# A change to a kernel

A Trainium2 kernel in raw Bass. Each change is traced through the code before it is run; then its result is given, and at the end why.

## The inputs

From the reference program:

~~~python
kernel_name = 'mk_adaln_d1_jaxref_r4_31f03b'
_drawn_inputs = setup_inputs
def setup_inputs(seed: int=0):
    np.random.seed(seed)
    _w = jnp.asarray
    def _L0_attn_setup():
        import jax, jax.numpy as jnp
        import numpy as np
        B, S, D = (8, 2048, 256)
        MIN_RAD, MAX_RAD = (0.9, 0.999)
        def _a_param_init(key, d):
            unif = jax.random.uniform(key, (d,))
            a = 0.5 * jnp.log(unif * (MAX_RAD ** 2 - MIN_RAD ** 2) + MIN_RAD ** 2)
            return jnp.log(jnp.exp(-a) - 1.0)
        key = jax.random.key(seed)
        ks = jax.random.split(key, 6)
        s = 1.0 / np.sqrt(D)
        return {'x': jax.random.normal(ks[0], (B, S, D), jnp.float32), 'W_in': jax.random.normal(ks[1], (D, D), jnp.float32) * s, 'b_in': jnp.zeros((D,), jnp.float32), 'W_gx': jax.random.normal(ks[2], (D, D), jnp.float32) * s, 'b_gx': jnp.zeros((D,), jnp.float32), 'W_ga': jax.random.normal(ks[3], (D, D), jnp.float32) * s, 'b_ga': jnp.zeros((D,), jnp.float32), 'a_param': _a_param_init(ks[4], D), 'W_out': jax.random.normal(ks[5], (D, D), jnp.float32) * s, 'b_out': jnp.zeros((D,), jnp.float32)}
    _L0_attn_in = _L0_attn_setup()
    def _L0_ffn_setup():
        import jax, jax.numpy as jnp
        import numpy as np
        N, T, D = (4, 1024, 256)
        NUM_EXPERTS = 8
        EXPERT_CAP = 2.0
        MLP_RATIO = 4
        HIDDEN = MLP_RATIO * D
        key = jax.random.key(seed)
        k1, k2, k3, k4 = jax.random.split(key, 4)
        x = jax.random.normal(k1, (N, T, D), dtype=jnp.float32)
        gate_w = jax.random.truncated_normal(k2, -2.0, 2.0, (D, NUM_EXPERTS), dtype=jnp.float32) * 0.02
        w1 = jax.random.normal(k3, (NUM_EXPERTS, D, HIDDEN), dtype=jnp.float32) * 0.02
        w2 = jax.random.normal(k4, (NUM_EXPERTS, HIDDEN, D), dtype=jnp.float32) * 0.02
        return {'x': x, 'gate_w': gate_w, 'w1': w1, 'w2': w2}
    _L0_ffn_in = _L0_ffn_setup()
    _L0_c = _w((lambda *s: np.random.randn(*s).astype(np.float32) * 0.05)(4, 256))
    _L0_wmod = _w((lambda *s: np.random.randn(*s).astype(np.float32) * 0.05)(256, 6 * 256) * 256 ** (-0.5))
    _d = {'L0_attn_x': _L0_attn_in['x'], 'L0_attn_W_in': _L0_attn_in['W_in'], 'L0_attn_b_in': _L0_attn_in['b_in'], 'L0_attn_W_gx': _L0_attn_in['W_gx'], 'L0_attn_b_gx': _L0_attn_in['b_gx'], 'L0_attn_W_ga': _L0_attn_in['W_ga'], 'L0_attn_b_ga': _L0_attn_in['b_ga'], 'L0_attn_a_param': _L0_attn_in['a_param'], 'L0_attn_W_out': _L0_attn_in['W_out'], 'L0_attn_b_out': _L0_attn_in['b_out'], 'L0_ffn_gate_w': _L0_ffn_in['gate_w'], 'L0_ffn_w1': _L0_ffn_in['w1'], 'L0_ffn_w2': _L0_ffn_in['w2'], 'L0_c': _L0_c, 'L0_wmod': _L0_wmod}
    _x0 = _d['L0_attn_x']
    _d['L0_attn_x'] = jax.random.normal(jax.random.fold_in(jax.random.key(seed), 1), (4, 2048, 256), dtype=_x0.dtype)
    del _x0
    return _d
def setup_inputs(seed=0):
    import zlib
    import numpy as np
    out = dict(_drawn_inputs(seed))
    spreads = {'L0_attn_b_in': (0.0, 0.1),
     'L0_attn_b_gx': (0.0, 0.8),
     'L0_attn_b_ga': (0.0, 0.8),
     'L0_attn_b_out': (0.0, 0.342)}
    factors = {'L0_ffn_gate_w': 8.0, 'L0_ffn_w1': 8.0, 'L0_ffn_w2': 8.0}
    for name, (base, spread) in spreads.items():
        noise = np.random.default_rng([zlib.crc32(name.encode()), seed]).standard_normal(out[name].shape)
        drawn = base * np.exp(spread * noise) if base else spread * noise
        out[name] = jnp.asarray(drawn.astype(out[name].dtype))
    for name, factor in factors.items():
        out[name] = (out[name] * factor).astype(out[name].dtype)
    return out
~~~

## The kernel

This version passes the check below. Parts that the changes do not touch are left out, as marked.

~~~python
from contextlib import ExitStack
import concourse.bass as bass
from concourse import mybir
F32 = mybir.dt.float32
F32R = mybir.dt.float32r
BF16 = mybir.dt.bfloat16
I32 = mybir.dt.int32
ALU = mybir.AluOpType
ACT = mybir.ActivationFunctionType
AX = mybir.AxisListType
P = 128
EPS = 1e-5
# ... lines 13 to 16 left out
class Nth:
    def __init__(self, i, n, span):
        self.i, self.n, self.span = i, n, span
    def count(self, per, k=0):
        v = per * self.n + k
        return v if self.i is None else (per * self.span) * self.i + v
    def turn(self, slots, per=16):
        v = per * (self.n // slots + 1)
        return v if self.i is None else (per * self.span // slots) * self.i + v
    def block(self, size):
        v = self.n // size
        return v if self.i is None else (self.span // size) * self.i + v
    def has(self, back):
        return self.i is not None or self.n >= back
def adaln_kernel(nc, x, W_in, b_in, W_gx, b_gx, W_ga, b_ga, a_param, W_out, b_out, gate_w, w1, w2, c, wmod, out):
    B, S, D = x.shape
    E, _, H = w1.shape
    KD = D // P
    KH = H // P
    TOK = B * S
    GT = 512
    TT = GT // P
    NG = TOK // GT
    GB = S // GT
    ST = S // P
    CAPK = CAP * S // E
    CT = CAPK // P
    NMOD = 6
# ... lines 45 to 51 stand in the diff
    def rows(dram, first):
        return dram[bass.ds(first, GT), :].rearrange("(t p) d -> p t d", p=P)
    def runs(dram, first):
        return dram[bass.ds(first, GT), :].rearrange("(p t) d -> p t d", p=P)
    keep = ExitStack()
    with keep:
        def sbk(name, shape, dt=F32):
            return keep.enter_context(nc.sbuf_tensor(name, shape, dt))
        def sem(name):
            return keep.enter_context(nc.semaphore(name))
        held = [sem(f"waited_{n}") for n in ("pool", "act", "dve", "sp", "pe")]
        psum = [keep.enter_context(nc.psum_tensor(f"psum{n}", [P, 2, 512], F32)) for n in range(4)]
        ident = sbk("ident", [P, P])
        gb_bc = sbk("gb_bc", [P, B, D])
        cb1 = sbk("cb1", [P, B, KD])
        sbc = sbk("sbc", [P, B, KD])
        scores = sbk("scores", [P, B, ST, E])
        PB = B // 2
        w_raw = sbk("w_raw", [P, 4 * H])
        w1_raw = w_raw[:, 0:KD * H].rearrange("p (k h) -> p k h", k=KD)
        w2_raw = w_raw[:, KD * H:2 * KD * H].rearrange("p (k d) -> p k d", k=KH)
        w1_v = w1.rearrange("e (k p) h -> e p k h", p=P)
        w2_v = w2.rearrange("e (k p) d -> e p k d", p=P)
        scratch = sbk("scratch", [P, 4 * GB * D])
        slot_lo_f = sbk("slot_lo_f", [P, B, ST, E])
        slot_hi_f = sbk("slot_hi_f", [P, B, ST, E])
        rel = sbk("rel", [P, P], I32)
        rel7 = sbk("rel7", [P, P], I32)
# ... lines 80 to 83 left out
        c4 = sbk("c4", [P, CT])
# ... lines 85 to 124 left out
        class Choice:
# ... lines 126 to 156 left out
            def decide(self, n):
# ... lines 158 to 160 left out
                dve.tensor_scalar(flip[:], psR[:, COUNTS_AT:COUNTS_AT + PB], float(CAPK), float(bit), ALU.is_lt,
                                  ALU.mult).then_inc(q_bit[p], 1)
# ... lines 163 to 239 left out
        ZEROS = 8
# ... lines 241 to 296 left out
        x1 = [sbr(f"x1_{n}", [P, TT, D]) for n in range(2)]
# ... lines 298 to 308 left out
        s_w = {n: sem(f"W_{n}_loaded") for n in ("in", "gx", "ga", "out", "gate")}
# ... lines 310 to 362 left out
        r_x1s = [sem(f"x1_stored{n}") for n in range(2)]
# ... lines 364 to 371 left out
        def stages(s):
            return [g if 0 <= g < NG else None for g in (s, s - 1, s - 2, s - 3, s - 4)]
        with nc.Block() as block:
            @block.sync
            def _(sp):
                def load_x(g):
                    if g >= XR:
                        sp.wait_ge(r_x1, g - XR + 1)
                    sp.dma_start(x_buf[g % XR][:], rows(x_rows, g * GT)).then_inc(r_x[g % XR], 16)
# ... lines 381 to 393 left out
                acc_flat = [t.rearrange("(p r) d -> p (r d)", p=P) for t in acc_dram]
                for s in range(1, LAST + 1):
                    _, _, _, d, _ = stages(s)
                    if s + 1 < NG:
# ... lines 398 to 406 left out
                    if 3 <= s < 3 + ZEROS:
                        if s == 3:
                            sp.wait_ge(s_one, 1)
                        half, part = divmod(s - 3, ZEROS // 2)
# ... lines 411 to 417 stand in the diff
                        store_probs(sp, 0)
                sp.wait_ge(s_zero, 16 * ZEROS)
                sp.wait_ge(f_first, 32)
                sp.wait_ge(q_pz[0], 16)
                for n in range(2):
                    sp.wait_ge(r_x1s[n], 16 * (NG // 2))
                    sp.wait_ge(r_z2s[n], 16 * (NG // 2))
            @block.gpsimd
            def _(pool):
# ... lines 427 to 433 left out
                def rstd(g, var, ve, rs, known, used, steps):
# ... lines 435 to 437 left out
                    pool.tensor_scalar(ve[:], var, EPS, None, ALU.add).then_inc(steps, 1)
# ... lines 439 to 441 left out
                for s in range(LAST + 1):
                    a, _, _, d, _ = stages(s)
                    if s == 3:
# ... lines 445 to 451 left out
                        pool.iota(c4[:], [[1, CT]], base=0, channel_multiplier=0,
# ... lines 453 to 459 left out
            def _(act):
# ... lines 461 to 464 left out
                act.dma_start(G_raw[:], gate_w.rearrange("(k p) n -> p k n", p=P)).then_inc(s_w["gate"], 16)
                act.dma_start(bout_bc[:], b_out.rearrange("(o n) -> o n", o=1).to_broadcast([P, D])).then_inc(s_bo, 16)
# ... lines 467 to 469 left out
                act.activation(Wu[0][:], W_raw["in"][:], ACT.Copy).then_inc(s_hi, 1)
                act.wait_ge(s_abs, 2)
                act.activation(ap["exp"][:], ap["abs"][:], ACT.Exp, scale=-1.0).then_inc(s_exp, 1)
# ... lines 473 to 476 left out
                for n, (ps, W) in enumerate(((psA, Wa), (psX, Wx))):
                    act.wait_ge(s_wp, n + 1)
                    act.activation(W[0][:], ps[:, :, 0:D], ACT.Copy).then_inc(s_hi, 1)
# ... lines 480 to 487 left out
                def keep_z2T(g):
# ... lines 489 to 491 left out
                    act.activation(z2T[:], psX[:], ACT.Copy).then_inc(r_z2T, 1)
                def hi_h(g):
# ... lines 494 to 496 left out
                    act.activation(hT[0][:], hs[g % 2][:], ACT.Copy).then_inc(r_hh, 1)
                def gate_a(g):
# ... lines 499 to 509 left out
                    for m in range(KD):
                        ins = act.activation(a2_t[g % 2][:, m, :], ta[:, m, :], ACT.Exp, bias=decay2[:, m:m + 1],
                                             scale=decay2[:, m:m + 1])
# ... lines 513 to 515 left out
                    for m in range(KD):
                        ins = act.activation(a_t[g % 2][:, m, :], ta[:, m, :], ACT.Exp, bias=decay[:, m:m + 1],
                                             scale=decay[:, m:m + 1])
# ... lines 519 to 526 left out
                def scale(g):
# ... lines 528 to 530 left out
                    act.activation(sc_t[:], a2_t[g % 2][:], ACT.Sqrt, bias=quarter[:, 0:1], scale=0.25).then_inc(r_sc, 1)
# ... lines 532 to 548 left out
            def _(dve):
                done = [0]
                def step(ins):
                    ins.then_inc(s_abs, 1)
                    done[0] += 1
                    dve.wait_ge(s_abs, done[0])
# ... lines 555 to 585 left out
                def gated_u(g):
# ... lines 587 to 598 left out
                    dve.scalar_tensor_tensor(out=b_t[:], in0=tx[g % 2][:], scalar=1.0, in1=p_t[:],
                                             op0=ALU.add, op1=ALU.mult).then_inc(r_b, 1)
# ... lines 601 to 617 left out
                def residual(g):
                    dve.wait_ge(r_O, g + 1)
                    if g >= 2:
                        dve.wait_ge(r_x1s[g % 2], 16 * (g // 2))
                        dve.wait_ge(r_z2, g - 1)
                    dve.tensor_tensor(x1[g % 2][:], O_tok, x_buf[g % XR][:], ALU.add).then_inc(r_x1, 1)
# ... lines 624 to 634 left out
                def clip(g):
                    dve.wait_ge(r_a2, g + 1)
                    dve.tensor_scalar(a2_t[g % 2][:], a2_t[g % 2][:], 1.0, -1.0, ALU.min, ALU.mult).then_inc(r_m, 1)
                def keep_scores(g):
# ... lines 639 to 641 left out
                    dve.tensor_tensor(scores[:, b, TT * q:TT * (q + 1), :], S_tok,
                                      sb_bc[:, b:b + 1, :].to_broadcast([P, TT, E]), ALU.add).then_inc(r_se, 1)
# ... lines 644 to 646 left out
                def signed(ps, out, steps, n):
                    dve.wait_ge(s_row, n)
                    dve.tensor_scalar(g_sign[:], ps, 0.0, 2.0, ALU.is_ge, ALU.mult).then_inc(steps, 1)
                    dve.tensor_scalar(g_mag[:], ps, -1.0, MOD_MIN, ALU.mult, ALU.max).then_inc(steps, 1)
# ... lines 651 to 653 left out
                    dve.scalar_tensor_tensor(out=out[:], in0=g_sign[:], scalar=-1.0, in1=g_mag[:],
                                             op0=ALU.add, op1=ALU.mult).then_inc(steps, 1)
                    dve.wait_ge(steps, 4)
                def scale_w_out(b):
                    if b >= 2:
                        dve.wait_ge(r_O, GB * (b - 1))
                    dve.tensor_tensor(Wout_f[:], W_raw["out"][:], ga_bc[:, b:b + 1, :].to_broadcast([P, KD, D]),
                                      ALU.mult).then_inc(s_wo, 1)
# ... lines 662 to 667 left out
                def setup_first():
                    dve.wait_ge(s_silu, 1)
                    dve.tensor_copy(spread[:], silu_c[:].unsqueeze(3).to_broadcast([P, KD, B, P])).then_inc(s_spr, 1)
# ... lines 671 to 690 left out
                    step(dve.scalar_tensor_tensor(out=ap["sp"][:], in0=bcol["a"][:], scalar=0.0, in1=ap["l1"][:],
                                                  op0=ALU.max, op1=ALU.add))
                    step(dve.tensor_scalar(decay[:], ap["sp"][:], -GATE_C / 2, None, ALU.mult))
                    step(dve.tensor_scalar(decay2[:], ap["sp"][:], -GATE_C, None, ALU.mult))
# ... lines 695 to 700 left out
                    dve.tensor_scalar(ca1[:], cols[:, 1], 1.0, None, ALU.add).then_inc(s_kept, 1)
                def setup_biases():
                    dve.wait_ge(s_mod, 2)
                    dve.tensor_tensor(bias_u[:], psO[:, 1, 0:KD * B].rearrange("p (m b) -> p b m", m=KD),
                                      bcol["in"][:].unsqueeze(1).to_broadcast([P, B, KD]), ALU.add).then_inc(s_bu, 1)
                    dve.wait_ge(s_bp, 1)
                    for n, (half, out) in enumerate(((half_bga, half_ba), (half_bgx, half_bx))):
                        at = psO[:, 1, 16 * (n + 1):16 * (n + 1) + KD * B].rearrange("p (m b) -> p b m", m=KD)
                        dve.scalar_tensor_tensor(out=out[:], in0=at, scalar=0.5,
                                                 in1=half[:].unsqueeze(1).to_broadcast([P, B, KD]),
                                                 op0=ALU.mult, op1=ALU.add).then_inc(s_bg, 1)
# ... lines 712 to 714 left out
                    dve.tensor_scalar(cb1[:], cols[:, 1], 1.0, None, ALU.add).then_inc(s_kept, 1)
                def setup_scores():
                    dve.wait_ge(s_kept, 4)
                    dve.wait_ge(s_row, 2)
                    dve.tensor_copy(spread[:], sbc[:].rearrange("p b k -> p k b").unsqueeze(3)
                                    .to_broadcast([P, KD, B, P])).then_inc(s_sbs, 1)
                    dve.wait_ge(s_w["gate"], 16)
# ... lines 722 to 726 left out
                    dve.tensor_copy(sb_bc[:], psT[:, 1, 0:B * E].rearrange("p (b e) -> p b e", e=E)).then_inc(s_gw, 1)
                def setup_out():
                    signed(psO[:].rearrange("p h (q d) -> p (h q) d", d=D), ga_bc, s_ga, 1)
                    dve.wait_ge(s_bo, 16)
                    dve.tensor_tensor(g_mag[:], ga_bc[:], bout_bc[:].unsqueeze(1).to_broadcast([P, B, D]), ALU.mult).then_inc(s_ga, 1)
# ... lines 732 to 743 left out
                def choice_constants():
                    dve.wait_ge(q_con, 6)
                    dve.tensor_scalar(rel7[:], rel[:], E - 1, None, ALU.bitwise_and).then_inc(q_conv, 1)
# ... lines 747 to 749 left out
                    dve.scalar_tensor_tensor(out=before_e[:], in0=rel[:], scalar=float(P), in1=same_e[:],
                                             op0=ALU.is_gt, op1=ALU.mult).then_inc(q_conv, 1)
# ... lines 752 to 759 left out
                for s in range(1, LAST + 1):
                    a, c_, r_, d, e_ = stages(s)
                    n = rounds_in(s)
                    if s == PAIR_AT:
                        dve.wait_ge(s_zero, 16 * ZEROS)
                        dve.wait_ge(r_se, 2 * GB)
# ... lines 766 to 814 left out
            def _(pe):
# ... lines 816 to 831 left out
                def on_all_partitions(out_, part):
                    for b in range(B):
                        for k in range(KD):
                            last = pe.matmul(out_[:, b // 2, (b % 2) * D:(b % 2 + 1) * D], spread[:, k, b, :],
                                             wmod_sb[:, k, part * D:(part + 1) * D], start=(k == 0), stop=(k == KD - 1))
                    last.then_inc(s_row, 1)
# ... lines 838 to 880 left out
                def setup_scores():
                    pe.wait_ge(s_sbs, 1)
                    pe.wait_ge(s_w["gate"], 16)
# ... lines 884 to 893 left out
                for s in range(1, LAST + 1):
# ... lines 895 to 911 left out
                    if e_ is not None:
                        pe.wait_ge(r_z2, e_ + 1)
                        pe.wait_ge(r_tx, min(s - 1, NG))
                        turned(psX, z2[e_ % 2]).then_inc(r_T2, 1)
                    if d is not None:
                        pe.wait_ge(r_hl, d + 1)
                        pe.wait_ge(s_wo, 3 * (d // GB) + 3)
# ... lines 919 to 945 left out
                    if e_ is not None:
# ... lines 947 to 949 left out
                        pe.wait_ge(r_lo, min(s, NG))
                        if e_ >= 1:
                            pe.wait_ge(r_se, e_)
                        for t in range(TT):
                            for k in range(KD):
                                ins = pe.matmul(S_tok[:, t, :], z2T[:, k, t * P:(t + 1) * P], Gb[:, e_ // GB, k, :],
# ... lines 956 to 958 left out
                    if c_ is not None:
# ... lines 960 to 980 left out
        def sbf(name, shape, dt=F32):
            return moe.enter_context(nc.sbuf_tensor(name, shape, dt))
        VALS = 2
        LOADS = (0, 1, 2, 3, 0, 1, 4, 5, 6, 7)
# ... lines 985 to 998 stand in the diff
            return [(n, q) for n in range(1, NL) for q in range(4) if SPLIT_IN[n][q] == u]
        for n in range(2, NL):
            assert all(SPLIT_IN[n][q] > LAST_OF[n - 2] + q // 2 for q in range(4)) and SPLIT_IN[n][3] < FIRST_OF[n]
        w1_s = [[sbf(f"w1_{n}{q}", [P, KD, H], F32R) for q in range(2)] for n in range(2)]
        w2_s = [[sbf(f"w2_{n}{q}", [P, KH, D], F32R) for q in range(2)] for n in range(2)]
        oh = [sbf(f"oh{n}", [P, ST, CT], BF16) for n in range(2)]
        idx_cur = [sbf(f"idx_cur{n}", [P, CT], I32) for n in range(4)]
        g_cur = [sbf(f"g_cur{n}", [P, CT, 1]) for n in range(2)]
        slot_u = [sbf(f"slot_u{n}", [P, ST, 1]) for n in range(2)]
        vals_u = [sbf(f"vals_u{n}", [P, ST, VALS, CT], BF16) for n in range(2)]
        place = [sbf(f"place{n}", [P, ST, P], BF16) for n in range(2)]
        lists = [sbf(f"lists{n}", [P, VALS, CT]) for n in range(2)]
        rows_in = [sbf(f"rows_in{n}", [P, CT, D + E]) for n in range(2)]
        xf = sbf("xf", [P, KD, CAPK])
        xT = [sbf(f"xT{q}", [P, KD, CAPK], F32R) for q in range(2)]
        HF = 4
        hf = [sbf(f"hf{n}", [P, CAPK]) for n in range(HF)]
        hidT = [sbf(f"hidT{q}", [P, KH, CAPK], F32R) for q in range(2)]
        rows_y = [sbf(f"rows_y{n}", [P, CT, D]) for n in range(2)]
        def quarter_of(w_s, q):
            raw, parts, half = (w1_raw, w1_s[w_s], q) if q < 2 else (w2_raw, w2_s[w_s], q - 2)
            return raw, parts, slice(half, half + 1) if q < 2 else slice(half * KH // 2, (half + 1) * KH // 2)
# ... lines 1021 to 1026 left out
        f_lm = sem("list_in_psum")
        f_lc = sem("list_copied")
        f_idx = sem("idx_cur_ready")
        f_g = sem("g_cur_ready")
        f_in = [sem(f"rows_gathered{n}") for n in range(2)]
        f_T = sem("rows_turned")
# ... lines 1033 to 1035 left out
        f_H = sem("hidden_in_psum")
        f_hf = sem("hidden_ready")
        f_hh = sem("hidT_hi_ready")
        f_hl = sem("hidT_lo_ready")
# ... lines 1040 to 1045 stand in the diff
                 + [sbf(f"res_t{n}", [P, TT, D])[:] for n in range(2)])
        SA, SR = len(acc_t), len(res_t)
        acc16 = [sbf(f"acc16_{n}", [P, TT, D], BF16) for n in range(GB)]
        AHEAD_A, AHEAD_R = SA, SR - 1
# ... lines 1050 to 1077 stand in the diff
        assert PER_STEP * (CHOSEN_IN - 1) == BITS and UNITS[CHOSEN_IN + LISTED][1] >= PB
        def list_psum(u):
            return psY[:, 0, 8 * u:8 * u + VALS * CT] if u < LISTED else psT[:, 0, 0:VALS * CT]
        def rounds_in(u):
            return [(u - 1) * PER_STEP + j for j in range(PER_STEP)] if 1 <= u < CHOSEN_IN else [None] * PER_STEP
        with nc.Block() as block:
            @block.sync
            def _(sp):
                store_probs(sp, 1)
                for n in range(1, NL):
                    if n == 1:
                        sp.wait_ge(f_w0, 4)
                    sp.wait_ge(f_ws, 8 * (n - 1) + 4)
                    sp.dma_start(w1_raw[:], w1_v[LOADS[n]]).then_inc(f_w1, 16)
                    sp.wait_ge(f_ws, 8 * (n - 1) + 8)
# ... lines 1093 to 1106 stand in the diff
                for k in range(AHEAD_R):
                    load_x1(k)
                for k in range(AHEAD_A):
                    load_acc(k)
                for k in range(NG):
                    sp.wait_ge(o_r, k + 1)
# ... lines 1113 to 1123 stand in the diff
            def _(pool):
                def fetch(u):
                    pool.wait_ge(f_idx, u + 1)
                    if u >= 2:
                        pool.wait_ge(f_T, u - 1)
                        pool.wait_ge(f_g, u - 1)
                    if UNITS[u][1] >= PB:
                        pool.wait_ge(q_pz[1], 16)
                    pool.sem_inc(held[0], 1)
                    for t in range(CT):
                        pool.indirect_dma_start(rows_in[u % 2][:, t, :], None, z_dram[UNITS[u][1] // PB],
                                                bass.IndirectOffsetOnAxis(ap=idx_cur[u % 4][:, t:t + 1], axis=0))\
# ... lines 1136 to 1163 stand in the diff
                    b = UNITS[u][1]
                    act.wait_ge(f_T, u + 1)
                    if u >= 1:
                        act.wait_ge(f_x, u)
                    for k in range(KD):
                        ins = act.activation(xf[:, k, :], psT[:, k, :], ACT.Identity, bias=sbc[:, b, k:k + 1],
                                             scale=cb1[:, b, k:k + 1])
                    ins.then_inc(f_xf, 1)
                    act.wait_ge(f_xf, u + 1)
                    if u >= 1:
                        act.wait_ge(f_H, KH * u)
# ... lines 1175 to 1192 stand in the diff
                    raw, parts, at = quarter_of(0, q)
                    act.activation(parts[0][:, at, :], raw[:, at, :], ACT.Copy).then_inc(f_w0, 1)
                for u in range(NU):
                    turned_rows(u)
                    if u >= 1:
                        weigh(u - 1)
                    for m in range(KH):
                        act.wait_ge(f_H, KH * u + m + 1)
                        if KH * u + m + 1 > HF:
                            act.wait_ge(f_hl, KH * u + m + 1 - HF)
                        act.activation(hf[m % HF][:], H_bank[m % 4], ACT.Gelu_apprx_tanh).then_inc(f_hf, 1)
                        act.wait_ge(f_hf, KH * u + m + 1)
                        if m == 0 and u >= 1:
                            act.wait_ge(f_Y, 2 * u)
                        act.activation(hidT[0][:, m, :], hf[m % HF][:], ACT.Copy).then_inc(f_hh, 1)
                        k = along(u, m)
# ... lines 1209 to 1216 stand in the diff
                def split_chunk(n, q):
                    raw, parts, at = quarter_of(n % 2, q)
                    dve.wait_ge(f_w1 if q < 2 else f_w2, 16 * n)
                    if n >= 2 and q < 2:
                        dve.wait_ge(f_H, KH * (LAST_OF[n - 2] + 1))
                    elif n >= 2:
                        dve.wait_ge(f_Y, 2 * (LAST_OF[n - 2] + 1))
# ... lines 1224 to 1232 left out
                def slots_of(u):
                    n, b, e = u % 2, UNITS[u][1], LOADS[UNITS[u][0]]
                    if u >= 2:
                        dve.wait_ge(f_lm, u - 1)
                    dve.tensor_copy(slot_u[n][:], slot_lo_f[:, b, :, e:e + 1]).then_inc(f_se, 1)
                    dve.tensor_tensor(oh[n][:], slot_hi_f[:, b, :, e:e + 1].to_broadcast([P, ST, CT]),
                                      c4[:].unsqueeze(1).to_broadcast([P, ST, CT]), ALU.is_equal).then_inc(f_se, 1)
                    dve.wait_ge(f_se, 3 * u + 2)
                    dve.tensor_tensor(vals_u[n][:], oh[n][:].unsqueeze(2).to_broadcast([P, ST, VALS, CT]),
                                      tv[:, b * ST:(b + 1) * ST, :].unsqueeze(3).to_broadcast([P, ST, VALS, CT]),
                                      ALU.mult).then_inc(f_se, 1)
                    dve.wait_ge(f_se, 3 * u + 3)
                def places_of(u, half):
                    n = u % 2
                    for t in range(half * ST // 2, (half + 1) * ST // 2):
                        ins = dve.tensor_scalar(place[n][:, t, :], row_id[:], slot_u[n][:, t, 0:1], None, ALU.is_equal)
                    ins.then_inc(f_pl, 1)
                def keep_list(u):
                    n = u % 2
                    dve.wait_ge(f_lm, u + 1)
                    dve.tensor_copy(lists[n][:], list_psum(u).rearrange("p (v c) -> p v c", v=VALS)).then_inc(f_lc, 1)
                    dve.wait_ge(f_lc, u + 1)
                    if u >= 4:
# ... lines 1256 to 1266 stand in the diff
                        dve.wait_ge(f_H, KH * u)
                    dve.tensor_tensor(xT[1][:], xf[:], xT[0][:].bitcast(F32), ALU.subtract).then_inc(f_x, 1)
                def keep_gates(u):
                    e = LOADS[UNITS[u][0]]
                    dve.wait_ge(f_T, u + 1)
                    if u >= 2:
                        dve.wait_ge(f_y, 2 * u - 2)
                    dve.tensor_copy(g_cur[u % 2][:], rows_in[u % 2][:, :, D + e:D + e + 1]).then_inc(f_g, 1)
                def lo(u, m):
                    dve.wait_ge(f_hh, KH * u + m + 1)
                    dve.tensor_tensor(hidT[1][:, m, :], hf[m % HF][:], hidT[0][:, m, :].bitcast(F32),
                                      ALU.subtract).then_inc(f_hl, 1)
                def list_first(u):
                    slots_of(u)
                    for half in range(2):
                        places_of(u, half)
                def bits(before, n):
                    if before is not None:
                        chosen.decide(before)
                    if n is not None:
# ... lines 1287 to 1296 left out
                for u in range(NU):
                    v = u + LISTED if u + LISTED < NU else None
# ... lines 1299 to 1306 left out
                    elif v:
# ... lines 1308 to 1312 left out
                    elif v:
# ... lines 1314 to 1323 left out
                    for m in range(KH):
# ... lines 1325 to 1334 left out
                        if late and m in (2, 4):
                            places_of(v, m // 2 - 1)
                        if v and m == (5 if late else 3):
                            keep_list(v)
# ... lines 1339 to 1349 stand in the diff
                    pe.wait_ge(f_in[u % 2], 16 * CT * (u // 2 + 1))
                    if u >= 1:
                        pe.wait_ge(f_xf, u)
                        pe.wait_ge(f_xh, u)
                        pe.wait_ge(f_lc, min(u + LISTED, NU))
                        if 2 <= u <= CHOSEN_IN:
                            pe.wait_ge(q_bit[1], 3 * PER_STEP * (u - 1))
                        elif u == CHOSEN_IN + 1:
# ... lines 1358 to 1360 left out
                    for t in range(CT):
                        for k in range(KD):
                            ins = pe.transpose(psT[:, k, t * P:(t + 1) * P], rows_in[u % 2][:, t, k * P:(k + 1) * P],
                                               ident[:])
                    ins.then_inc(f_T, 1)
                def make_list(u):
                    for t in range(ST):
                        if t % (ST // 2) == 0:
                            pe.wait_ge(f_pl, 2 * u + t // (ST // 2) + 1)
                        ins = pe.matmul(list_psum(u), place[u % 2][:, t, :], vals_u[u % 2][:, t, :, :],
                                        start=(t == 0), stop=(t == ST - 1))
                    ins.then_inc(f_lm, 1)
                def count(u, n):
                    if n is not None:
                        pe.wait_ge(f_xf, u + 1)
                        sum_hits(pe, 1, n)
                def layer2(u, between):
# ... lines 1378 to 1393 stand in the diff
                    v = u + LISTED if u + LISTED < NU else None
                    late = u == CHOSEN_IN
                    n3, n4, n5 = rounds_in(u)[3:]
                    pe.wait_ge(f_x, u + 1)
                    pe.wait_ge(f_ws, 8 * n + 4)
                    for m in range(KH):
# ... lines 1400 to 1403 left out
                        if KH * u + m + 1 > 4:
                            pe.wait_ge(f_hf, KH * u + m + 1 - 4)
                        terms = [(k, q) for k in range(KD) for q in PASSES]
                        for x_, (k, (qs, qm)) in enumerate(terms):
                            ins = pe.matmul(H_bank[m % 4], w1_s[n % 2][qs][:, k, m * P:(m + 1) * P], xT[qm][:, k, :],
# ... lines 1409 to 1428 left out
                for u in range(NU):
# ... lines 1430 to 1453 left out
~~~

## The check

Each version is built for the chip and then run in the instruction-level simulator with its race detector on. The run must end, and the outputs must be finite and agree with the reference within bounds. A version can fail by a data race, a semaphore race, a deadlock, NaN or inf, wrong values, a read of memory that it has not written, or a refusal by the build. The simulator fills memory that was never written with NaN and refuses most reads of bytes that still belong to an earlier tile.

## Change 1, to the kernel above

~~~diff
--- before.py
+++ after.py
@@ -45,7 +45,7 @@
     assert D == 256 and CAPK == GT and ST * E == P and B == 4 and GB == 4
     PT = TOK // 2
     z_dram = [nc.dram_tensor(f"z_rows{p}", (PT, D + E), F32, kind="Internal").ap() for p in range(2)]
-    x1_dram = nc.dram_tensor("x1_rows", (TOK, D), F32, kind="Internal").ap()
+    x1_dram = [nc.dram_tensor(f"x1_rows{p}", (PT, D), F32, kind="Internal").ap() for p in range(2)]
     acc_dram = [nc.dram_tensor(f"ffn_rows{p}", (PT, D), F32, kind="Internal").ap() for p in range(2)]
     x_rows = x.rearrange("b s d -> (b s) d")
     out_rows = out.rearrange("b s d -> (b s) d")
@@ -411,7 +411,7 @@
                         sp.dma_start(acc_flat[half][:, part * ZERO:(part + 1) * ZERO], zero_row[:]).then_inc(s_zero, 16)
                     if d is not None:
                         sp.wait_ge(r_x1, d + 1)
-                        sp.dma_start(rows(x1_dram, d * GT), x1[d % 2][:]).then_inc(r_x1s[d % 2], 16)
+                        sp.dma_start(rows(x1_dram[d * GT // PT], d * GT % PT), x1[d % 2][:]).then_inc(r_x1s[d % 2], 16)
                         sp.wait_ge(r_z2, d + 1)
                         sp.dma_start(rows(z_dram[d * GT // PT], d * GT % PT)[:, :, 0:D], z2[d % 2][:]).then_inc(r_z2s[d % 2], 16)
                     if s == PAIR_AT + 1:
@@ -985,14 +985,17 @@
         NL = len(LOADS)
         UNITS = ([(0, 0), (0, 1), (1, 0), (1, 1)] + [(n, b) for half in ((0, 1), (2, 3)) for n in (2, 3) for b in half]
                  + [(4, 2), (4, 3), (5, 2), (5, 3)] + [(n, b) for n in (6, 7) for b in range(B)]
-                 + [(n, b) for half in ((0, 1), (2,), (3,)) for n in (8, 9) for b in half])
+                 + [(n, b) for half in ((0, 1), (2, 3)) for n in (8, 9) for b in half])
         NU = len(UNITS)
         assert sorted((LOADS[n], b) for n, b in UNITS) == [(e, b) for e in range(E) for b in range(B)]
         SPLIT_IN = {1: (0, 0, 1, 1), 2: (2, 2, 3, 3), 3: (4, 4, 5, 5), 4: (10, 10, 11, 11), 5: (12, 12, 13, 13),
                     6: (14, 14, 15, 15), 7: (16, 17, 18, 19), 8: (20, 21, 22, 23), 9: (24, 24, 25, 25)}
         FIRST_OF = [next(u for u in range(NU) if UNITS[u][0] == n) for n in range(NL)]
         LAST_OF = [max(u for u in range(NU) if UNITS[u][0] == n) for n in range(NL)]
-        DONE_IN = [max(u for u in range(NU) if UNITS[u][1] == b) for b in range(B)]
+        DIRECT = (NU - 2, NU - 1)
+        DONE_IN = [max(u for u in range(NU) if UNITS[u][1] == b and u not in DIRECT) for b in range(B)]
+        ADDS = [sum(1 for u in range(NU) if UNITS[u][1] == b and u not in DIRECT) for b in range(B)]
+        assert DONE_IN == [NU - 6 + b for b in range(B)] and [UNITS[u][1] for u in DIRECT] == [2, 3]
         def turn_of(u):
             return sum(1 for v in range(u) if UNITS[v][1] == UNITS[u][1])
         def splits_in(u):
@@ -1040,6 +1043,18 @@
         f_Y = sem("y_in_psum")
         f_y = sem("rows_y_ready")
         f_add = [sem(f"rows_added{b}") for b in range(B)]
+        f_Yh = sem("last_y_tile_in_psum")
+        f_yd = sem("last_rows_y_tile_ready")
+        f_io = sem("out_rows_known")
+        f_ga = [sem(f"summed_rows_gathered{n}") for n in range(2)]
+        f_gx = [sem(f"x1_rows_gathered{n}") for n in range(2)]
+        f_ds = sem("direct_steps")
+        f_do = sem("direct_rows_ready")
+        f_out = sem("direct_rows_stored")
+        acc_l = [place[n][:].rearrange("p t c -> p (t c)").bitcast(F32).rearrange("p (t d) -> p t d", d=D) for n in range(2)]
+        x1_l = [rows_in[n][:, :, 0:D] for n in range(2)]
+        o16 = [sbf(f"o16_{n}", [P, D], BF16) for n in range(2)]
+        idx_out = [sbf(f"idx_out{n}", [P, CT], I32) for n in range(2)]
         acc_t = [t.rearrange("p k n -> p (k n)")[:, h * TT * D:(h + 1) * TT * D].rearrange("p (t d) -> p t d", d=D)
                  for t in (w1_raw, w2_raw) for h in range(2)]
         res_t = ([scratch[:, n * TT * D:(n + 1) * TT * D].rearrange("p (t d) -> p t d", d=D) for n in range(4)]
@@ -1050,28 +1065,19 @@
         o_acc = [sem(f"acc_loaded{n}") for n in range(SA)]
         o_x1 = [sem(f"x1_loaded{n}") for n in range(SR)]
         o_16 = sem("acc16_ready")
-        o_pp = sem("gated_by_pool")
         o_pd = sem("gated_by_dve")
         o_r = sem("result_ready")
         o_out = [sem(f"out_stored{n}") for n in range(SR)]
-        POOL_GATES = [k < NG - GB or k % 2 == 1 for k in range(NG)]
-        def wait_gated(eng, k):
-            if POOL_GATES[k]:
-                eng.wait_ge(o_pp, sum(POOL_GATES[:k + 1]))
-            else:
-                eng.wait_ge(o_pd, k + 1 - sum(POOL_GATES[:k + 1]))
-        def gate(eng, k):
-            eng.wait_ge(o_16, k + 1)
-            return eng.tensor_tensor(acc_t[k % SA], acc16[k % GB][:], gb_bc[:, k // GB:k // GB + 1, :].to_broadcast([P, TT, D]),
-                                     ALU.mult)
         def along(u, m):
-            for b in range(B - 1):
+            for b in range(B):
                 if u == DONE_IN[b] + 2 and m % 2 == 1:
                     return b * GB + m // 2
             return None
         psH0, psH1, psY = psum[1:]
         H_bank = [psH0[:, 0, :], psH0[:, 1, :], psH1[:, 0, :], psH1[:, 1, :]]
         Y_tok = psY[:].rearrange("p h (q d) -> p (h q) d", d=D)
+        def y_tile(u, t):
+            return psY[:, t % 2, t // 2 * D:(t // 2 + 1) * D] if u == NU - 1 else Y_tok[:, t, :]
         LISTED = 2
         CHOSEN_IN = FIRST_OF[2] + 4 - LISTED
         PER_STEP = 6
@@ -1093,14 +1099,14 @@
                     sp.dma_start(w2_raw[:], w2_v[LOADS[n]]).then_inc(f_w2, 16)
                 def load_acc(k):
                     if k % GB == 0:
-                        sp.wait_ge(f_add[k // GB], 16 * CT * E)
+                        sp.wait_ge(f_add[k // GB], 16 * CT * ADDS[k // GB])
                     if k >= SA:
                         sp.wait_ge(o_r, k - SA + 1)
                     sp.dma_start(acc_t[k % SA], runs(acc_dram[k * GT // PT], k * GT % PT)).then_inc(o_acc[k % SA], 16)
                 def load_x1(k):
                     if k >= SR:
                         sp.wait_ge(o_out[k % SR], 16 * (k // SR))
-                    sp.dma_start(res_t[k % SR], runs(x1_dram, k * GT)).then_inc(o_x1[k % SR], 16)
+                    sp.dma_start(res_t[k % SR], runs(x1_dram[k * GT // PT], k * GT % PT)).then_inc(o_x1[k % SR], 16)
                 sp.wait_ge(f_ws, 8 * NL)
                 sp.wait_ge(q_pz[1], 16)
                 sp.wait_ge(q_step[1], SLOTS_DONE)
@@ -1113,11 +1119,8 @@
                     sp.dma_start(runs(out_rows, k * GT), res_t[k % SR]).then_inc(o_out[k % SR], 16)
                     if k + AHEAD_R < NG:
                         load_x1(k + AHEAD_R)
-                    if k + AHEAD_A < NG - GB:
+                    if k + AHEAD_A < NG:
                         load_acc(k + AHEAD_A)
-                    if k == NG - GB - 1:
-                        for last in range(NG - GB, NG):
-                            load_acc(last)
                 for n in range(SR):
                     sp.wait_ge(o_out[n], 16 * len(range(n, NG, SR)))
             @block.gpsimd
@@ -1136,28 +1139,49 @@
                             .then_inc(f_in[u % 2], 16)
                 def add(u):
                     b = UNITS[u][1]
-                    pool.wait_ge(f_y, 2 * u + 2)
                     if turn_of(u):
                         pool.wait_ge(f_add[b], 16 * CT * turn_of(u))
-                    pool.sem_inc(held[0], 1)
                     for t in range(CT):
+                        if t % 2 == 0:
+                            pool.wait_ge(f_y, 2 * u + t // 2 + 1)
+                            pool.sem_inc(held[0], 1)
                         pool.indirect_dma_start(acc_dram[b // PB],
                                                 bass.IndirectOffsetOnAxis(ap=idx_cur[u % 4][:, t:t + 1], axis=0),
                                                 rows_y[u % 2][:, t, :], None, compute_op=ALU.add).then_inc(f_add[b], 16)
+                def fetch_sums(u):
+                    n, b = u % 2, UNITS[u][1]
+                    pool.wait_ge(f_lm, NU)
+                    pool.wait_ge(f_T, u + 1)
+                    pool.wait_ge(f_g, u + 1)
+                    pool.wait_ge(f_add[b], 16 * CT * ADDS[b])
+                    pool.sem_inc(held[0], 1)
+                    for t in range(CT):
+                        pool.indirect_dma_start(acc_l[n][:, t, :], None, acc_dram[b // PB],
+                                                bass.IndirectOffsetOnAxis(ap=idx_cur[u % 4][:, t:t + 1], axis=0)).then_inc(f_ga[n], 16)
+                    for t in range(CT):
+                        pool.indirect_dma_start(x1_l[n][:, t, :], None, x1_dram[b // PB],
+                                                bass.IndirectOffsetOnAxis(ap=idx_cur[u % 4][:, t:t + 1], axis=0)).then_inc(f_gx[n], 16)
+                def store_direct(u):
+                    j, b = u - DIRECT[0], UNITS[u][1]
+                    pool.wait_ge(f_io, j + 1)
+                    for k in range(b * GB, (b + 1) * GB):
+                        pool.wait_ge(o_out[k % SR], 16 * (k // SR + 1))
+                    for t in range(CT):
+                        pool.wait_ge(f_do, CT * j + t + 1)
+                        pool.sem_inc(held[0], 1)
+                        pool.indirect_dma_start(out_rows, bass.IndirectOffsetOnAxis(ap=idx_out[j][:, t:t + 1], axis=0),
+                                                acc_l[u % 2][:, t, :], None).then_inc(f_out, 16)
                 fetch(0)
                 for u in range(NU):
                     if u + 1 < NU:
                         fetch(u + 1)
-                    if u >= 1:
+                    if u >= 1 and u - 1 not in DIRECT:
                         add(u - 1)
-                    for m in range(KH):
-                        k = along(u, m)
-                        if k is not None:
-                            gate(pool, k).then_inc(o_pp, 1)
-                add(NU - 1)
-                for k in range(NG - GB, NG):
-                    if POOL_GATES[k]:
-                        gate(pool, k).then_inc(o_pp, 1)
+                    if u in DIRECT:
+                        fetch_sums(u)
+                for u in DIRECT:
+                    store_direct(u)
+                pool.wait_ge(f_out, 16 * CT * 2)
             @block.scalar
             def _(act):
                 def turned_rows(u):
@@ -1175,18 +1199,22 @@
                     act.activation(xT[0][:], xf[:], ACT.Copy).then_inc(f_xh, 1)
                 def weigh(u):
                     act.wait_ge(f_g, u + 1)
-                    for h in range(2):
-                        act.wait_ge(f_Y, 2 * u + h + 1)
-                        if h == 0 and u >= 2:
-                            act.wait_ge(f_add[UNITS[u - 2][1]], 16 * CT * (turn_of(u - 2) + 1))
-                        for t in range(2 * h, 2 * h + 2):
-                            ins = act.activation(rows_y[u % 2][:, t, :], Y_tok[:, t, :], ACT.Copy,
-                                                 scale=g_cur[u % 2][:, t, 0:1])
-                        ins.then_inc(f_y, 1)
+                    if u >= 2:
+                        act.wait_ge(f_add[UNITS[u - 2][1]], 16 * CT * (turn_of(u - 2) + 1))
+                    for t in range(CT):
+                        if u == NU - 1 and t % 2 == 0:
+                            act.wait_ge(f_Yh, t // 2 + 1)
+                        elif u == NU - 1 or t % 2 == 0:
+                            act.wait_ge(f_Y, 2 * u + t // 2 + 1)
+                        ins = act.activation(rows_y[u % 2][:, t, :], y_tile(u, t), ACT.Copy, scale=g_cur[u % 2][:, t, 0:1])
+                        if u == NU - 1:
+                            ins.then_inc(f_yd, 1)
+                        elif t % 2 == 1:
+                            ins.then_inc(f_y, 1)
                 def round_sum(k):
                     act.wait_ge(o_acc[k % SA], 16 * (k // SA + 1))
                     if k >= GB:
-                        wait_gated(act, k - GB)
+                        act.wait_ge(o_pd, k - GB + 1)
                     act.activation(acc16[k % GB][:], acc_t[k % SA], ACT.Copy).then_inc(o_16, 1)
                 exp_scores(act, 1)
                 for q in range(4):
@@ -1209,8 +1237,6 @@
                         if k is not None:
                             round_sum(k)
                 weigh(NU - 1)
-                for k in range(NG - GB, NG):
-                    round_sum(k)
             @block.vector
             def _(dve):
                 chosen = Choice(dve, 1)
@@ -1256,11 +1282,30 @@
                         dve.wait_ge(f_add[UNITS[u - 4][1]], 16 * CT * (turn_of(u - 4) + 1))
                     dve.tensor_tensor(idx_cur[u % 4][:], lists[n][:, 0, :], lists[n][:, 1, :], ALU.add).then_inc(f_idx, 1)
                 def finish_sum(k):
-                    if not POOL_GATES[k]:
-                        gate(dve, k).then_inc(o_pd, 1)
-                    wait_gated(dve, k)
+                    dve.wait_ge(o_16, k + 1)
+                    dve.tensor_tensor(acc_t[k % SA], acc16[k % GB][:], gb_bc[:, k // GB:k // GB + 1, :].to_broadcast([P, TT, D]),
+                                      ALU.mult).then_inc(o_pd, 1)
+                    dve.wait_ge(o_pd, k + 1)
                     dve.wait_ge(o_x1[k % SR], 16 * (k // SR + 1))
                     dve.tensor_tensor(res_t[k % SR], acc_t[k % SA], res_t[k % SR], ALU.add).then_inc(o_r, 1)
+                def rows_of_out(u):
+                    dve.tensor_scalar(idx_out[u - DIRECT[0]][:], idx_cur[u % 4][:], PT, None, ALU.add).then_inc(f_io, 1)
+                def direct(u, t):
+                    j, b = u - DIRECT[0], UNITS[u][1]
+                    n, i = u % 2, CT * j + t
+                    if u == NU - 1:
+                        dve.wait_ge(f_yd, t + 1)
+                    else:
+                        dve.wait_ge(f_y, 2 * u + t // 2 + 1)
+                    dve.wait_ge(f_ga[n], 16 * CT)
+                    dve.tensor_tensor(acc_l[n][:, t, :], acc_l[n][:, t, :], rows_y[n][:, t, :], ALU.add).then_inc(f_ds, 1)
+                    dve.wait_ge(f_ds, 3 * i + 1)
+                    dve.tensor_copy(o16[t % 2][:], acc_l[n][:, t, :]).then_inc(f_ds, 1)
+                    dve.wait_ge(f_ds, 3 * i + 2)
+                    dve.tensor_tensor(acc_l[n][:, t, :], o16[t % 2][:], gb_bc[:, b, :], ALU.mult).then_inc(f_ds, 1)
+                    dve.wait_ge(f_ds, 3 * i + 3)
+                    dve.wait_ge(f_gx[n], 16 * CT)
+                    dve.tensor_tensor(acc_l[n][:, t, :], acc_l[n][:, t, :], x1_l[n][:, t, :], ALU.add).then_inc(f_do, 1)
                 def rows_lo(u):
                     dve.wait_ge(f_xh, u + 1)
                     if u >= 1:
@@ -1339,11 +1384,13 @@
                         if m == 5 and len(work) > 1:
                             split_chunk(*work[1])
                         k = along(u, m)
-                        if m == KH - 1 and k is not None:
-                            for done in range(k - GB + 1, k + 1):
-                                finish_sum(done)
-                for k in range(NG - GB, NG):
-                    finish_sum(k)
+                        if k is not None:
+                            finish_sum(k)
+                    if u == NU - 1:
+                        for d in DIRECT:
+                            rows_of_out(d)
+                            for t in range(CT):
+                                direct(d, t)
             @block.tensor
             def _(pe):
                 def turn(u):
@@ -1378,16 +1425,22 @@
                     n = UNITS[u][0]
                     pe.wait_ge(f_ws, 8 * n + 8)
                     for t in range(CT):
-                        if t % 2 == 0 and u >= 1:
+                        if u == NU - 1 and t >= 2:
+                            pe.wait_ge(f_yd, t - 1)
+                        elif u == NU - 1:
+                            pe.wait_ge(f_y, 2 * u + t - 1)
+                        elif t % 2 == 0 and u >= 1:
                             pe.wait_ge(f_y, 2 * u + t // 2 - 1)
                         terms = [(k, q) for k in range(KH) for q in PASSES]
                         for x_, (k, (qs, qm)) in enumerate(terms):
                             if t == 0 and x_ % len(PASSES) == 0:
                                 pe.wait_ge(f_hl, KH * u + k + 1)
-                            ins = pe.matmul(Y_tok[:, t, :], hidT[qs][:, k, t * P:(t + 1) * P], w2_s[n % 2][qm][:, k, :],
+                            ins = pe.matmul(y_tile(u, t), hidT[qs][:, k, t * P:(t + 1) * P], w2_s[n % 2][qm][:, k, :],
                                             start=(x_ == 0), stop=(x_ == len(terms) - 1))
                         if t % 2 == 1:
                             ins.then_inc(f_Y, 1)
+                        elif u == NU - 1:
+                            ins.then_inc(f_Yh, 1)
                         between(t)
                 def layer1(u):
                     n = UNITS[u][0]
~~~

### Trace

1. Diff inventory.
- `x1_dram` becomes two tensors of PT = 4096 rows. The phase-one store and `load_x1` index it by `// PT` and `% PT`.
- The tail of `UNITS` is reordered. `DIRECT` and `ADDS` are new, and `DONE_IN` excludes the direct units.
- New semaphores: `f_Yh`, `f_yd`, `f_io`, `f_ga`, `f_gx`, `f_ds`, `f_do`, `f_out`. New views: `acc_l` over `place`, `x1_l` over `rows_in`. New tiles: `o16`, `idx_out`.
- `o_pp`, `POOL_GATES`, `wait_gated` and `gate` go. `along` covers all four batches. `y_tile` gives unit 31 another order in psY.
- SP: `load_acc` waits on `ADDS`, and every load sits in the loop.
- Pool: `add` waits per pair; `fetch_sums` and `store_direct` are added; gating is removed.
- ACT: `weigh` goes per tile for unit 31; `round_sum` waits on `o_pd`; its tail loop goes.
- DVE: `finish_sum` gates itself; `rows_of_out` and `direct` are new. PE: `layer2(31)` gets new waits and increments.

2. Unit table. CAPK = 2·2048/8 = 512, CT = 4, KH = 8, NG = 16, NU = 4+8+4+8+8 = 32. Units 24–31 are (8,0),(8,1),(9,0),(9,1),(8,2),(8,3),(9,2),(9,3). `DIRECT` is (30, 31) with batches 2, 3. `DONE_IN` = [26,27,28,29] = NU−6+b, and `ADDS` = [8,8,7,7]. `SPLIT_IN[9]` = (24,24,25,25): LAST_OF[7] = 23 gives 24 > 23 and 25 > 24, and 25 < FIRST_OF[9] = 26. For n = 8, LAST_OF[6] = 19 and 23 < 24. The asserts hold.

3. Split x1. Group d = 8 stores at 4096//4096 = 1, offset 0; group 15 at offset 3584. `load_x1` uses the same map. `idx_cur` already addresses `z_dram[b//PB]` and `acc_dram[b//PB]`, which have PT rows, so it addresses `x1_dram[b//PB]` equally. The stores are waited by `sp.wait_ge(r_x1s[n], 16 * (NG // 2))` in the first block, ahead of the gathers.

4. `acc_l` bytes. `place[n]` holds 16·128·2 = 4096 bytes per partition, and CT·D·4 = 4096; the flattened view is contiguous. Could list 30 or 31 still be read from it? `make_list` reads `place` and increments `f_lm` on its last matmul; `pool.wait_ge(f_lm, NU)` asks for 32, so both lists are finished, and PE had itself waited on `f_pl`. Closed.

5. `x1_l`. Unit 30's rows in `rows_in[0]` are read by the transposes (`f_T` ≥ 31) and by `keep_gates` (`f_g` ≥ 31); `fetch_sums(30)` waits for both. For unit 31 the numbers are 32, and `fetch(31)` is awaited through `f_T`. No later `fetch` reuses a slot.

6. Sums complete? `f_add[2]` ≥ 16·4·7 = 448 needs add(28), issued in pool trip 29; `f_add[3]` needs add(29), in trip 30 before `fetch_sums(30)`. Each `add` still waits for earlier turns of its batch, so multiples of 64 come from finished units. Within `add`, tiles 0 and 1 go after `f_y` ≥ 2u+1, tiles 2 and 3 after 2u+2; `weigh` increments on odd t, and ACT's queue is FIFO, so both tiles of a pair are written.

7. `layer2(31)` and psY. Tiles 0 and 2 lie in bank 0, 1 and 3 in bank 1. Waits: t=0 `f_y` ≥ 61 (ACT has read bank 0 of unit 30), t=1 ≥ 62 (bank 1), t=2 `f_yd` ≥ 1, t=3 `f_yd` ≥ 2. ACT waits `f_Yh` 1, `f_Y` 63, `f_Yh` 2, `f_Y` 64; PE increments them in that order. The Trainium skill's PSUM page says a `first_mm` clears bits of the whole bank and that two engines in one bank × quadrant collide. Tile 2 starts after tile 0's group is finished and read, so neither occurs. Is a later `f_y` value needed? It stops at 62; `keep_gates(31)` asks for 60, `layer2(31)` 62, and add(31) is gone.

8. Closing sums, first trip. At u=28, m=1, `round_sum(0)` waits `o_acc[0]` ≥ 16. SP loads it after `f_add[0]` ≥ 512, from add(26) in pool trip 27, fed by `weigh(26)` in ACT trip 27. Middle: at u=30, k=8 needs `load_acc(8)`, issued after `o_r` 5 and `f_add[2]` 448, whose add(28) precedes. Last: k=12 at u=31 needs `f_add[3]` 448, whose `weigh(29)` is in ACT trip 30. Does the earlier SP wait at k=8 stall anything pool needs? Pool trip 30 needs `f_idx` 32 from `keep_list(31)` in DVE trip 29, where DVE waits only for groups 4–7, which depend on add(27). No cycle.

9. Buffers of the sums. `acc_t[k%4]` is reloaded after `o_r` ≥ k−3. `acc16[k%4]` is rewritten after `o_pd` ≥ k−3, by which the gate of k−4 has read it. DVE gates after `o_16`, waits `o_pd` k+1, then adds. `o_pd` is now raised by DVE for every group, so the count k+1 is exact.

10. `direct`. i = 4j+t; waits 3i+1, 3i+2, 3i+3 each follow the matching increment, so the same-engine hazards the Vector page warns of (DRAIN is no fence) are covered. `o16[t%2]` is rewritten after its reader was awaited. `f_ga[n]` and `f_gx[n]` reach 4·16 = 64, full counts. `rows_y[0]` is awaited by `f_y` 61/62 and `rows_y[1]` by `f_yd` t+1. No unit after 31 overwrites them.

11. `rows_of_out` reads `idx_cur` that DVE itself wrote, with no `f_idx` wait there. Is the write known finished? `fetch(31)` waits `f_idx` 32, its gather feeds `f_in`, PE's turn gives `f_T` 32, and DVE's `keep_gates(31)` waits that. Ordered. Adding 4096 is exact in fp32 (indices below 8192), and batches 2 and 3 do begin at row 4096. Pool waits `f_io` before the scatter.

12. Scatter against SP's stores of the same rows. For b=2, pool waits k=8..11: `o_out[2..5]` ≥ 32; for b=3, k=12..15: `o_out[0..3]` ≥ 48. A slot's next store follows `load_x1`, which waits for the full previous count, so the values cannot be met early. While unit 30 scatters, groups 12–15 may still be storing, in rows 6144 and up; unit 30 writes rows 4096–6143, so the bytes are disjoint. Row indices are distinct inside a unit. Pool ends with `f_out` ≥ 128.

13. Values: `out` = x1 + gb·bf16(acc + weighted y), the formula of `finish_sum`; other tokens keep SP's result. For the rows of the direct units the bf16 copy is made by DVE, into `o16`.

14. Space: `o16` and `idx_out` add about 1.1 KiB per partition; net nine semaphores are added. Neither total can be formed with the allocations left out.

15. Weighing. No fault was found. The riskiest new access is the scatter into `out_rows` over rows already stored, closed by the `o_out` waits in `store_direct`; next is the reuse of `place`, closed by `f_lm` ≥ NU. Residual doubt: unseen lines, the resizing bitcast and the integer immediate. The forecast is a pass.

Verdict before the run: it passes the check (chance of passing: 80 in 100).

### Result

The version passed the check. It also gave the right result on a Trainium2 chip.

## Why change 1 passed

A near version failed with a semaphore race:

~~~text
SemaphoreRace: DVE (I-9434) waits for semaphore $230 summed_rows_gathered >= 64, which can be met by Pool (I-5369) (incremented it to 16), Pool (I-5372) (incremented it to 32), Pool (I-5375) (incremented it to 48), Pool (I-5378) (incremented it to 64) and also by Pool (I-5398) (incremented it to 80), Pool (I-5401) (incremented it to 96), Pool (I-5404) (incremented it to 112), Pool (I-5407) (incremented it to 128): on hardware the wait may pass after either.
~~~

From that version to this one:

~~~diff
--- before.py
+++ after.py
@@ -1047,6 +1047,6 @@
         f_yd = sem("last_rows_y_tile_ready")
         f_io = sem("out_rows_known")
-        f_ga = sem("summed_rows_gathered")
-        f_gx = sem("x1_rows_gathered")
+        f_ga = [sem(f"summed_rows_gathered{n}") for n in range(2)]
+        f_gx = [sem(f"x1_rows_gathered{n}") for n in range(2)]
         f_ds = sem("direct_steps")
         f_do = sem("direct_rows_ready")
@@ -1158,8 +1158,8 @@
                     for t in range(CT):
                         pool.indirect_dma_start(acc_l[n][:, t, :], None, acc_dram[b // PB],
-                                                bass.IndirectOffsetOnAxis(ap=idx_cur[u % 4][:, t:t + 1], axis=0)).then_inc(f_ga, 16)
+                                                bass.IndirectOffsetOnAxis(ap=idx_cur[u % 4][:, t:t + 1], axis=0)).then_inc(f_ga[n], 16)
                     for t in range(CT):
                         pool.indirect_dma_start(x1_l[n][:, t, :], None, x1_dram[b // PB],
-                                                bass.IndirectOffsetOnAxis(ap=idx_cur[u % 4][:, t:t + 1], axis=0)).then_inc(f_gx, 16)
+                                                bass.IndirectOffsetOnAxis(ap=idx_cur[u % 4][:, t:t + 1], axis=0)).then_inc(f_gx[n], 16)
                 def store_direct(u):
                     j, b = u - DIRECT[0], UNITS[u][1]
@@ -1298,5 +1298,5 @@
                     else:
                         dve.wait_ge(f_y, 2 * u + t // 2 + 1)
-                    dve.wait_ge(f_ga, 16 * CT * (j + 1))
+                    dve.wait_ge(f_ga[n], 16 * CT)
                     dve.tensor_tensor(acc_l[n][:, t, :], acc_l[n][:, t, :], rows_y[n][:, t, :], ALU.add).then_inc(f_ds, 1)
                     dve.wait_ge(f_ds, 3 * i + 1)
@@ -1305,5 +1305,5 @@
                     dve.tensor_tensor(acc_l[n][:, t, :], o16[t % 2][:], gb_bc[:, b, :], ALU.mult).then_inc(f_ds, 1)
                     dve.wait_ge(f_ds, 3 * i + 3)
-                    dve.wait_ge(f_gx, 16 * CT * (j + 1))
+                    dve.wait_ge(f_gx[n], 16 * CT)
                     dve.tensor_tensor(acc_l[n][:, t, :], acc_l[n][:, t, :], x1_l[n][:, t, :], ALU.add).then_inc(f_do, 1)
                 def rows_lo(u):
~~~

The place most easily broken is the pair of new gathers in `fetch_sums`. Pool issues unit 30's gathers (four of sums, four of x1 rows) and then unit 31's with no wait for the first set's completion between them: `fetch_sums(31)` waits on `f_lm`, `f_T`, `f_g` and `f_add[3]`, none of which is raised by unit 30's gathers. Both sets can therefore be in flight at once.

What keeps it right is one semaphore per unit: `.then_inc(f_ga[n], 16)` with `dve.wait_ge(f_ga[n], 16 * CT)`, and the same for `f_gx`. Each semaphore receives exactly 4·16 = 64, so 64 means that all four gathers counted on it have landed.

The near version had a single `f_ga`, and DVE waited for `16 * CT * (j + 1)`. The message shows DVE waiting for 64 while increments of unit 30 (to 16 through 64) and of unit 31 (80 through 128) could both meet it. It names only `summed_rows_gathered`; `f_gx` had the same form, so it likely had the same fault (not run separately).

The deciding rule is in the message and on the Trainium skill's DMA page: DMAs in flight that share a semaphore can fill each other's count, so where a wait asks for one in-flight slot's count alone, that slot needs its own.

The trace in hindsight. Step 10 decided it, with "`f_ga[n]` and `f_gx[n]` reach 4·16 = 64, full counts"; it did not say that the two units' gathers overlap in flight, which is why the split by n matters. Step 12 applies a similar care to `o_out`, and its reload argument holds.

Step 9 says "`acc_t[k%4]` is reloaded after `o_r` ≥ k−3", which matches `k - SA + 1` with SA = 4. Step 14 leaves space unformed because allocations are left out; the pass settles that, and the doubts over the bitcast and the immediate in step 15. One clause of step 1 is false: "every load sits in the loop" overlooks the first `AHEAD_A` calls of `load_acc` and the first `AHEAD_R` of `load_x1`, which stand before the loop; what changed in it are the loads of the last batch, which were issued together at `k == NG - GB - 1` and now go one per trip.

To carry over. When a change issues indirect gathers for two units with no completion wait between them, and a wait asks for one unit's count alone, check that each unit's gathers raise their own semaphore, or that the second set is issued only after the first count was awaited.
